# A change to a kernel

A Trainium2 kernel in raw Bass. Each change is traced through the code before it is run; then its result is given, and at the end why.

## The inputs

From the reference program:

~~~python
kernel_name = 'mk_cond_seq_d2_seqx_r4_5a59b3'
~~~

The reference program's inputs, by name, type and shape:

~~~text
x: float32 [16, 256, 256]
cond_1024: float32 [16, 256]
fside_BxSxS_0: float32 [16, 256, 256]
mask_BxS_bk0: bool [16, 256]
L0_cond_sigmas: float32 [8, 1]
L0_cond_center_shift: float32 [8, 1]
L0_cond_gamma: float32 [256]
L0_cond_beta: float32 [256]
L1_cond_attn_norm_w: float32 [256]
L1_cond_qkv_w: float32 [768, 256]
L1_cond_qkv_b: float32 [768]
L1_cond_out_w: float32 [256, 256]
L1_cond_out_b: float32 [256]
L1_cond_film_w: float32 [512, 256]
L1_cond_film_b: float32 [512]
L1_cond_sq_norm_w: float32 [256]
L1_cond_s_norm_w: float32 [256]
L1_cond_mha_in_w: float32 [768, 256]
L1_cond_mha_in_b: float32 [768]
L1_cond_mha_out_w: float32 [256, 256]
L1_cond_mha_out_b: float32 [256]
L1_cond_gate_w: float32 [256, 512]
L1_cond_gate_b: float32 [256]
L1_cond_ffn_norm_w: float32 [256]
L1_cond_gu_w: float32 [2048, 256]
L1_cond_gu_b: float32 [2048]
L1_cond_down_w: float32 [256, 1024]
L1_cond_down_b: float32 [256]
~~~

## The kernel

This version passes the check below. Parts that the changes do not touch are left out, as marked.

~~~python
import math
from contextlib import ExitStack
import numpy as np
import concourse.bass as bass
from concourse import mybir
F32 = mybir.dt.float32
U8 = mybir.dt.uint8
ALU = mybir.AluOpType
ACT = mybir.ActivationFunctionType
AX = mybir.AxisListType
P = 128
B = 16
L = 256
C = 256
KN = 8
TAPS = 15
NT = 2
# ... lines 18 to 22 left out
NPAIR = KN // 2
# ... lines 24 to 28 left out
def shape_tables():
# ... lines 30 to 50 left out
    out = {"t_F": F, "t_FT": F.T, "t_W": W, "t_taps": taps, "t_avg": avg, "t_eye": np.eye(P),
           "t_cos": rope(c16), "t_sin": rope(s16)}
    return {n: np.ascontiguousarray(a.astype(np.float32)) for n, a in out.items()}
def tiles(v):
    return v.rearrange("(t p) n -> p t n", p=P)
def at(b, per, n):
    return b * per + n
def build(nc, d, out):
    with ExitStack() as ctx:
        psum = ctx.enter_context(nc.psum_tensor("bank", [P, 8 * 512], F32))
        ps = [psum[:, 512 * i:512 * (i + 1)] for i in range(8)]
        def sb(name, shape, dt=F32):
# ... lines 63 to 69 stand in the diff
        QR = sb("QR", [P, NT, B])
        qg = sb("qg", [P, NT, B])
        RG = sb("RG", [P, L])
        BP = sb("BP", [P, L])
        filmG = sb("filmG", [P, NT, B])
        filmS = sb("filmS", [P, NT, B])
        keybias = sb("keybias", [P, NT, B])
        vrow = sb("vrow", [P, B])
        w_qkv = sb("w_qkv", [P, NT, 3 * L])
        w_out = sb("w_out", [P, NT, L])
        w_min = sb("w_min", [P, NT, 3 * L])
        w_mout = sb("w_mout", [P, NT, L])
        w_gate = sb("w_gate", [P, 4, L])
        w_gu = sb("w_gu", [P, NT, 2 * HID])
        w_down = sb("w_down", [P, MT, L])
# ... lines 85 to 93 left out
        n_s = sb("n_s", [P, NT])
        n_ffn = sb("n_ffn", [P, NT])
        mhalf = sb("mhalf", [P, NT])
        weights_in = sem("weights_in")
        layer1 = [(w_qkv[:], tiles(d["qkv_wT"])), (w_out[:], tiles(d["out_wT"])),
                  (w_min[:], tiles(d["mha_in_wT"])), (w_mout[:], tiles(d["mha_out_wT"])),
                  (w_gate[:], tiles(d["gate_wT"])), (w_gu[:], tiles(d["gu_wT"])),
                  (w_down[:], tiles(d["down_wT"])),
# ... lines 102 to 105 left out
                  (n_s[:], d["s_norm_w"]), (n_ffn[:], d["ffn_norm_w"])]
        with ExitStack() as first_ctx:
            def sb1(name, shape, dt=F32):
# ... lines 109 to 114 stand in the diff
            avg = sb1("avg", [P, P])
            q16 = sb1("q16", [B, L])
# ... lines 117 to 128 left out
            sT8 = sb1("sT8", [P, NT, KN, B])
# ... lines 130 to 143 left out
            half = sb1("half", [P, P + 1])
            mf = sb1("mf", [B, C])
# ... lines 146 to 152 stand in the diff
            tables_in = sem1("tables_in")
            x_in = [sem1(f"x_in{i}") for i in range(2)]
            xT_ps, xT_sb, blur_in = sem1("xT_ps"), sem1("xT_sb"), sem1("blur_in")
            D_ps, D_sb = sem1("D_ps"), sem1("D_sb")
            consts = sem1("consts")
            q_ps, q_sb, qr_ps, qr_sb = sem1("q_ps"), sem1("q_sb"), sem1("qr_ps"), sem1("qr_sb")
            film_ps, film_th = sem1("film_ps"), sem1("film_th")
            mask_ok, maskT_ps, maskT_sb = sem1("mask_ok"), sem1("maskT_ps"), sem1("maskT_sb")
            q8_sb, s_sb, sb_ps = sem1("q8_sb"), sem1("s_sb"), sem1("sb_ps")
            step = sem1("step")
            gz_ok, ge_ok = sem1("gz_ok"), sem1("ge_ok")
            blur_ok, blurT_ps, blurT_sb = sem1("blur_ok"), sem1("blurT_ps"), sem1("blurT_sb")
            V_ps, at0_ok, mean_ps = sem1("V_ps"), sem1("at0_ok"), sem1("mean_ps")
            prod_ok, root_ok, th_ok = sem1("prod_ok"), sem1("root_ok"), sem1("th_ok")
# ... lines 167 to 173 stand in the diff
                     (avg[:], d["t_avg"]), (m8[:], d["mask"]),
                     (gamma[:], d["gamma"]), (beta[:], d["beta"]),
                     (n_attn[:], d["attn_norm_w"]), (filmW[:], tiles(d["film_wT"])),
# ... lines 177 to 180 left out
            def _(sp):
                for dst, src in small[0::2]:
                    sp.dma_start(dst, src).then_inc(tables_in, 16)
                for s in range(2):
                    sp.dma_start(xb[:, s], tiles(d["x"][s])).then_inc(x_in[s], 16)
                with sp.Fori(0, B // 2 - 1) as two:
# ... lines 187 to 192 stand in the diff
                    pool.dma_start(sig[i * B:(i + 1) * B, :],
                                   d["sigmas"][i].partition_broadcast(B)).then_inc(blur_in, 16)
# ... lines 195 to 204 left out
            def _(act):
# ... lines 206 to 209 left out
                for ft in range(NT):
                    nc.scalar.activation(film[:, 0, ft, :], ps[6][:, ft * B:(ft + 1) * B], ACT.Tanh,
                                         bias=filmB[:, ft:ft + 1]).then_inc(film_th, 1)
                for ft in range(NT):
                    a = nc.scalar.activation(filmS[:, ft, :], ps[6][:, (2 + ft) * B:(3 + ft) * B], ACT.Identity,
                                             bias=filmB[:, 2 + ft:3 + ft])
                a.then_inc(film_th, 1)
                act.wait_ge(gz_ok, 1)
                nc.scalar.activation(g[:], g[:], ACT.Exp, scale=-0.5, accum_out=gs[:, 3:4]).then_inc(ge_ok, 1)
                with act.Fori(0, B // 2) as two:
                    for s in range(2):
                        act.wait_ge(xT_ps, two * 2 + s + 1)
                        for lt in range(NT):
                            nc.scalar.activation(xT[:, bass.ds(two * 2 + s, 1), lt, :], ps[s][:, lt * C:(lt + 1) * C], ACT.Copy,
                                                 accum_out=csum[:, lt, bass.ds(two * 2 + s, 1)]).then_inc(xT_sb, 1)
# ... lines 225 to 227 left out
                nc.scalar.activation(w[:], w[:], ACT.Tanh, scale=0.05).then_inc(th_ok, 1)
                with act.Fori(0, B) as b:
# ... lines 230 to 242 stand in the diff
                for lt in range(NT):
                    m = nc.tensor.transpose(ps[7][:, lt * B:(lt + 1) * B], q16[:, lt * P:(lt + 1) * P], eye[0:B, 0:B])
                m.then_inc(q_ps, 1)
                pe.wait_ge(mask_ok, 1)
                for t in range(NT):
                    m = nc.tensor.transpose(ps[5][:, t * B:(t + 1) * B], mf[:, t * P:(t + 1) * P], eye[0:B, 0:B])
                m = nc.tensor.matmul(ps[5][:, 2 * B:3 * B], allpad[:, 1:2].broadcast_to([B, P]), eye[0:B, 0:B],
# ... lines 250 to 252 left out
                for mt in range(4):
                    for kt in range(NT):
                        m = nc.tensor.matmul(ps[6][:, mt * B:(mt + 1) * B], filmW[:, kt, mt * P:(mt + 1) * P],
                                             qT[:, kt, :], start=(kt == 0), stop=(kt == 1))
# ... lines 257 to 277 left out
                def spectrum_x(s, batch):
                    pe.wait_ge(xT_sb, batch * 2 + 6)
                    pe.wait_ge(D_sb, batch + 1)
# ... lines 281 to 316 left out
                with pe.Fori(0, B) as b:
                    for pr in range(NPAIR):
                        pe.wait_ge(E_ok, at(b, NPAIR, pr + 1))
                        for lt in range(NT):
                            pe.wait_ge(abs_ok, at(b, 8, 2 * pr + lt + 1))
# ... lines 322 to 324 left out
                            m.then_inc(y_ps, 1)
                pe.wait_ge(bn_ok, 2)
                for n in range(2):
                    for lt in range(NT):
                        m = nc.tensor.matmul(ps[4 + n][:, lt * P:(lt + 1) * P],
                                             st[:, 5 + n, lt:lt + 1].broadcast_to([P, P]), eye[:],
# ... lines 331 to 333 left out
            def _(dve):
# ... lines 335 to 338 left out
                    dve.wait_ge(step, n[0])
                dve.sem_inc(D_sb, 2)
# ... lines 341 to 347 stand in the diff
                link(nc.vector.tensor_scalar(allpad[:, 1:2], allpad[:, 0:1], -1.0, 1.0, ALU.mult, ALU.add))
                nc.vector.tensor_scalar(mf[:], mf[:], allpad[:, 1:2], NEG, ALU.mult, ALU.mult).then_inc(mask_ok, 1)
# ... lines 350 to 355 left out
                nc.vector.tensor_copy(QR[:], ps[4][:, 0:2 * B]).then_inc(qr_sb, 1)
                dve.wait_ge(film_th, 3)
                link(nc.vector.tensor_scalar(film[:, 1], film[:, 0], 0.1, 1.0, ALU.mult, ALU.add))
# ... lines 359 to 361 left out
                for lt in range(NT):
                    v = nc.vector.tensor_copy(qT8[:, lt], qT[:, lt, :].unsqueeze(1).broadcast_to([P, KN, B]))
                v.then_inc(q8_sb, 1)
                dve.wait_ge(blur_in, 16 * 2 * KN)
# ... lines 366 to 442 left out
                nc.vector.tensor_copy(wT[:, 0], ps[3][:, 0:P]).then_inc(wT_sb, 1)
                nc.vector.tensor_copy(wT[:, 1], ps[3][:, P:2 * P]).then_inc(wT_sb, 1)
# ... lines 445 to 447 left out
                def spectrum(b, pr, batch):
                    dve.wait_ge(y_ps, at(b, 8, 2 * pr + 2))
                    for kt in range(NT):
                        for j in range(2):
                            e = nc.vector.tensor_scalar(
                                E[:, pr % 2, kt, j, :], D[:, bass.ds(batch, 1), kt, :],
                                wT[:, kt, 2 * pr + j, bass.ds(batch, 1)], QR[:, kt, bass.ds(batch, 1)],
                                ALU.mult, ALU.add)
                    e.then_inc(E_ok, 1)
                def turn(b, last=False):
                    for pr in range(NPAIR):
                        if pr < NPAIR - 1:
                            spectrum(b, pr + 1, b)
# ... lines 461 to 467 stand in the diff
                                in1=xT[:, bass.ds(b, 1), lt, :].broadcast_to([P, 2, C]),
                                op0=ALU.mult, op1=ALU.add,
                                accum_out=sums[:, lt, bass.ds(b * NPAIR + pr, 1)]).then_inc(o_ok, 1)
                spectrum(0, 0, 0)
# ... lines 472 to 478 stand in the diff
                nc.vector.tensor_scalar(st[:, 0, :], st[:, 0, :], 1.0 / N, None, ALU.mult)
                link(nc.vector.tensor_scalar(st[:, 1, :], st[:, 1, :], 1.0 / N, BN_EPS, ALU.mult, ALU.add))
# ... lines 481 to 487 left out
                for lt in range(NT):
                    nc.vector.tensor_scalar(qg[:, lt, :], qT[:, lt, :], st[:, 5, lt:lt + 1], None, ALU.mult)
# ... lines 490 to 495 left out
        with ExitStack() as second_ctx:
            def sb2(name, shape, dt=F32):
                return second_ctx.enter_context(nc.sbuf_tensor(name, shape, dt))
            def sem2(name):
# ... lines 500 to 508 stand in the diff
            qgs = sb2("qgs", [P, NT])
            QGB = sb2("QGB", [P, L])
            score = sb2("score", [P, NT, KN])
# ... lines 512 to 541 left out
            orec = sb2("orec", [P, 4, NT * 4])
            O = sb2("O", [P, NT, L])
# ... lines 544 to 552 stand in the diff
            poolstep = sem2("poolstep")
            ms_ok = [sem2(f"ms_ok{i}") for i in range(4)]
            mse_ok = [sem2(f"mse_ok{i}") for i in range(4)]
            rs_ok = [sem2(f"rs_ok{i}") for i in range(4)]
            kb_ok, mobv_ok, tok0b_ok, tok2b_ok = sem2("kb_ok"), sem2("mobv_ok"), sem2("tok0b_ok"), sem2("tok2b_ok")
            srcT_ps, srcT_ok, kv_ps, kv_ok = sem2("srcT_ps"), sem2("srcT_ok"), sem2("kv_ps"), sem2("kv_ok")
            X1_ok, X1T_ps, X1T_ok = sem2("X1_ok"), sem2("X1T_ps"), sem2("X1T_ok")
            qkv_ps, qk_ok, v_ok, rsin_ok, rcos_ok, qp_ok = (sem2(n) for n in
                ("qkv_ps", "qk_ok", "v_ok", "rsin_ok", "rcos_ok", "qp_ok"))
            QKT_ps, QKT_ok = sem2("QKT_ps"), sem2("QKT_ok")
            S_ps, max_ok, qmax_ps, qmax_ok, St_ps, Pt_ok, O_ps = (sem2(n) for n in
                ("S_ps", "max_ok", "qmax_ps", "qmax_ok", "St_ps", "Pt_ok", "O_ps"))
            Oh_ok, Og_ps, div_ok, O_ok = (sem2(n) for n in
                ("Oh_ok", "Og_ps", "div_ok", "O_ok"))
            OT_ps, OT_ok = sem2("OT_ps"), sem2("OT_ok")
            att_ps, tok1_ok, tok1T_ps, tok1T_ok = sem2("att_ps"), sem2("tok1_ok"), sem2("tok1T_ps"), sem2("tok1T_ok")
            X2T_ok, cq_ps, cq_ok = sem2("X2T_ok"), sem2("cq_ps"), sem2("cq_ok")
            upd_ps, upd_ok, updT_ps, updT_ok = sem2("upd_ps"), sem2("upd_ok"), sem2("updT_ps"), sem2("updT_ok")
            gate_ps, z_ok, zt_ok, tok2_ok = sem2("gate_ps"), sem2("z_ok"), sem2("zt_ok"), sem2("tok2_ok")
            X3_ok, X3T_ps, X3T_ok = sem2("X3_ok"), sem2("X3T_ps"), sem2("X3T_ok")
            gu_ps, act_ok, prod2_ok, hid_ok, down_ps, res_ok = (sem2(n) for n in
                ("gu_ps", "act_ok", "prod2_ok", "hid_ok", "down_ps", "res_ok"))
            clear_ok = sem2("clear_ok")
            NG = 8
            NW = 16
            FIRST_MIX_BANKS = (0, 1, 2, 3, 0, 1, 2, 3)
            MIX_BANKS = (5, 6, 7, 7, 7, 6, 7, 1)
            OUT_BANKS, QUERY_BANKS, MOUT_BANKS, GATE_BANKS = (2, 0), (2, 1), (2, 1), (3, 0)
            HEAD_BANKS = (4, 5, 6, 7)
            def after(b):
                return (b + 1) % B
            def turned(engine, t, e):
                def places(v, odd):
                    return v[:, t, :].rearrange("p (n e) -> p n e", e=2)[:, :, odd]
                return engine.tensor_tensor(places(QKr, e), places(QK, 1 - e), places(rope_sin, e), ALU.mult)
# ... lines 588 to 608 stand in the diff
                nc.gpsimd.memset(QP[:], 0.0).then_inc(poolstep, 1)
                for a in range(2):
# ... lines 611 to 613 left out
                nc.gpsimd.memset(QP[:, :, H:2 * H, MAX_COL:MAX_COL + 1], 1.0).then_inc(pads_ok, 1)
                nc.gpsimd.memset(QP[:, :, 0:H, ONE_COL:ONE_COL + 1], 1.0).then_inc(pads_ok, 1)
# ... lines 616 to 633 stand in the diff
                    nb = b + 1
                    pool.wait_ge(tok0_ok, b + 1)
                    nc.gpsimd.tensor_tensor(tok0b[:], tok0[:], b_out[:].unsqueeze(1).broadcast_to([P, NT, L]),
                                            ALU.add).then_inc(tok0b_ok, 1)
                    pool.wait_ge(rope_in, 32)
# ... lines 639 to 643 left out
                    for t in range(NT):
                        c = nc.gpsimd.tensor_copy(
# ... lines 646 to 663 stand in the diff
                    mean_to_rstd(nb, 1)
            @block.scalar
            def _(act):
                def squares_of(n, t, ready=None):
                    for tt in range(NT):
                        if ready:
# ... lines 670 to 686 stand in the diff
                        a_ = nc.scalar.activation(score[:, ct, :], score[:, ct, :], ACT.Exp, bias=smax[:, ct:ct + 1],
                                                  accum_out=ssum[:, ct:ct + 1])
                    a_.then_inc(sexp_ok, 1)
                def heads_T_out(b, a):
                    for g4 in range(4):
                        act.wait_ge(QKT_ps, at(b, 8, 4 * a + g4 + 1))
                        nc.scalar.activation(QKT[:, g4, :], ps[HEAD_BANKS[g4]][:], ACT.Copy).then_inc(QKT_ok, 1)
                def maxima_out(b, a, g):
                    act.wait_ge(qmax_ps, at(b, NG, 4 * a + g + 1))
                    nc.scalar.activation(QKT[:, g, 0:C], ps[4][:, 0:C], ACT.Copy).then_inc(qmax_ok, 1)
                def exponents(b, a, g, pair):
                    act.wait_ge(St_ps, at(b, NW, 8 * a + 2 * g + pair + 1))
                    if g >= 2 and pair == 0:
                        act.wait_ge(O_ps, at(b, NG, 4 * a + g - 1))
                    nc.scalar.activation(Pt[:, g % 2, 2 * pair:2 * pair + 2].rearrange("p j t c -> p (j t c)"),
                                         psum[:, 4 * 512:6 * 512], ACT.Exp).then_inc(Pt_ok, 1)
                def values_out(b, a, g):
                    act.wait_ge(O_ps, at(b, NG, 4 * a + g + 1))
                    nc.scalar.activation(Oh[:, g % 2], ps[6][:, 0:C], ACT.Copy).then_inc(Oh_ok, 1)
                def attention(b, a, early, between):
# ... lines 707 to 711 left out
                    for g in range(1, 4):
                        early(g)
                        maxima_out(b, a, g)
                        values_out(b, a, g - 1)
                        exponents(b, a, g, 0)
# ... lines 717 to 748 stand in the diff
                            for ft in range(NT):
                                s_ = nc.scalar.activation(srcT[:, ft, :], ps[7][:, ft * C:(ft + 1) * C], ACT.Copy,
                                                          scale=n_s[:, ft:ft + 1])
                            s_.then_inc(srcT_ok, 1)
# ... lines 753 to 762 stand in the diff
                    act.wait_ge(tok1T_ps, b + 1)
                    for ft in range(NT):
                        a_ = nc.scalar.activation(XT[:, ft, :], ps[5][:, ft * C:(ft + 1) * C], ACT.Copy,
# ... lines 766 to 780 stand in the diff
                    act.wait_ge(updT_ps, b + 1)
                    nc.scalar.activation(updT[:], ps[5][:], ACT.Copy).then_inc(updT_ok, 1)
# ... lines 783 to 789 stand in the diff
                                             scale=n_ffn[:, ft:ft + 1]).then_inc(X3T_ok, 1)
                    for m in range(MT):
# ... lines 792 to 794 left out
                        nc.scalar.activation(th[:, m % 2, :], ps[m % 4][:, 0:C], ACT.Tanh, scale=0.5,
                                             bias=b_guh[:, m:m + 1])
                        nc.scalar.activation(val[:, m % 2, :], ps[m % 4][:, C:2 * C], ACT.Identity, scale=0.5,
# ... lines 798 to 805 stand in the diff
            @block.tensor
            def _(pe):
                def turn(bank, t, done, ready=None):
                    for tt in range(NT):
                        if ready:
                            pe.wait_ge(ready[0], at(ready[1], NT, tt + 1))
                        for ft in range(NT):
                            m = nc.tensor.transpose(ps[bank][:, ft * C + tt * P:ft * C + (tt + 1) * P],
                                                    t[:, tt, ft * P:(ft + 1) * P], eye[:])
                    m.then_inc(done, 1)
                def project(bank, col, tt, xT, wt, lo, n):
                    for kt in range(NT):
                        m = nc.tensor.matmul(ps[bank][:, col:col + n], xT[:, kt, tt * P:(tt + 1) * P],
                                             wt[:, kt, lo:lo + n], start=(kt == 0), stop=(kt == NT - 1))
                    return m
                def gain_rows(m):
                    pe.wait_ge(qgs_ok, m + 1)
                    for lt in range(NT):
# ... lines 824 to 838 stand in the diff
                            for tt in range(NT):
                                h0 = part * H + 4 * g4
                                m = nc.tensor.transpose(
                                    ps[HEAD_BANKS[g4]][:, part * C + tt * P:part * C + (tt + 1) * P],
                                    QP[:, tt, h0:h0 + 4, :].rearrange("p h e -> p (h e)"), eye[:])
# ... lines 844 to 873 left out
                def values(b, a, g):
# ... lines 875 to 890 left out
                def attention(b, a, fill):
# ... lines 892 to 898 left out
                    for g in range(1, 4):
                        if g < 3:
                            scores(b, a, g + 1)
                        else:
                            fill("last maxima")
                        turn_maxima(b, a, g)
                        values(b, a, g - 1)
                        scores_T(b, a, g, 0)
                        turn_values(b, a, g - 1)
                        fill("pair", g)
                        scores_T(b, a, g, 1)
                    fill("last exponents")
                    values(b, a, 3)
                    fill("last values")
                    turn_values(b, a, 3)
# ... lines 914 to 934 stand in the diff
                    pe.wait_ge(v_ok, at(b, 2, 2))
                    turn_heads(b, 0)
# ... lines 937 to 984 stand in the diff
                    pe.wait_ge(OT_ok, at(b, 2, 2))
# ... lines 986 to 992 stand in the diff
                                pe.wait_ge(updT_ok, b + 1)
                            xT_ = tok1T if kt < 2 else updT
# ... lines 995 to 1003 stand in the diff
                                pe.wait_ge(hid_ok, at(b, MT, m_ - 3))
                            for part in range(2):
                                for kt in range(NT):
                                    if m_ == 0 and part == 0:
                                        pe.wait_ge(X3T_ok, at(b, NT, kt + 1))
                                    c0 = part * HID + m_ * P
                                    m = nc.tensor.matmul(ps[m_ % 4][:, part * C:(part + 1) * C],
                                                         w_gu[:, kt, c0:c0 + P], XT[:, kt, :],
                                                         start=(kt == 0), stop=(kt == 1))
# ... lines 1013 to 1021 left out
            def _(dve):
                def gain(m, batch):
                    nc.vector.tensor_copy(qgs[:], qg[:, :, bass.ds(batch, 1)]).then_inc(qgs_ok, 1)
# ... lines 1025 to 1027 left out
                def scores_of(m, i):
                    dve.wait_ge(o2_ok, at(m, KN, i + 1))
                    if i == 0:
                        dve.wait_ge(QGB_ok, m + 1)
                    for ct in range(NT):
                        if i >= 1:
                            dve.wait_ge(dot_ok, at(m, NT * KN, NT * (i - 1) + ct + 1))
                        nc.vector.tensor_tensor_reduce(dead[:, ct], o2[:, i, ct, :], QGB[:], 1.0, 0.0, ALU.mult,
                                                       ALU.add, score[:, ct, i:i + 1]).then_inc(dot_ok, 1)
                def scores_max(m):
                    dve.wait_ge(dot_ok, at(m, NT * KN, NT * KN))
                    nc.vector.tensor_reduce(smax[:], score[:], AX.X, ALU.max, negate=True).then_inc(score_ok, 1)
                def weigh(m, i):
# ... lines 1041 to 1043 left out
                    for ct in range(NT):
# ... lines 1045 to 1047 left out
                        else:
                            dve.wait_ge(wsum_ok, at(m, 19, NT * i + ct))
                            nc.vector.scalar_tensor_tensor(out=tok0[:, ct, :], in0=o2[:, i, ct, :],
                                                           scalar=score[:, ct, i:i + 1], in1=tok0[:, ct, :],
                                                           op0=ALU.mult, op1=ALU.add).then_inc(wsum_ok, 1)
                def normalise(m):
                    for ct in range(NT):
                        dve.wait_ge(wsum_ok, at(m, 19, 16 + ct))
# ... lines 1056 to 1059 left out
                    nc.vector.tensor_tensor(tok0[:], tok0[:], BP[:].unsqueeze(1).broadcast_to([P, NT, L]),
                                            ALU.add).then_inc(tok0_ok, 1)
# ... lines 1062 to 1068 left out
                def kv_out(b, tt):
# ... lines 1070 to 1073 left out
                    nc.vector.scalar_tensor_tensor(
                        out=heads(VP[1][:, tt, 0:H * VW], VW)[:, :, 0:HD], in0=heads(ps[tt][:, L:2 * L]),
                        scalar=rstd[:, 0, tt:tt + 1], in1=heads(b_min[:, 2 * L:3 * L]),
                        op0=ALU.mult, op1=ALU.add).then_inc(kv_ok, 1)
# ... lines 1078 to 1104 left out
                dve.sem_inc(out_done, 16)
                dve.sem_inc(res_ok, 1)
# ... lines 1107 to 1116 left out
                dve.wait_ge(rope_in, 32)
                with dve.Fori(0, B) as b:
                    nb = b + 1
                    gain(nb, after(b))
                    nc.vector.tensor_scalar(mobv[:], b_mout[:], vrow[:, bass.ds(b, 1)], None, ALU.mult).then_inc(mobv_ok, 1)
                    for tt in range(NT):
                        dve.wait_ge(qkv_ps, at(b, 4, 2 * tt + 1))
                        nc.vector.tensor_tensor(QK[:, tt, :], ps[2 * tt][:], b_qkv[:, 0:2 * L], ALU.add).then_inc(qk_ok, 1)
# ... lines 1125 to 1129 left out
                        nc.vector.tensor_tensor(heads(VP[0][:, tt, 0:H * VW], VW)[:, :, 0:HD],
                                                heads(ps[2 * tt + 1][:, 0:L]), heads(b_qkv[:, 2 * L:3 * L]),
                                                ALU.add).then_inc(v_ok, 1)
                    for tt in range(NT):
                        dve.wait_ge(rcos_ok, at(b, 2, tt + 1))
                        dve.wait_ge(rsin_ok, at(b, 2, tt + 1))
                        nc.vector.tensor_tensor(QP[:, tt, :, 0:HD], heads(QKc[:, tt, :]), heads(QKr[:, tt, :]),
                                                ALU.add).then_inc(qp_ok, 1)
# ... lines 1138 to 1148 left out
                    for tt in range(NT):
                        dve.wait_ge(att_ps, at(b, 2, tt + 1))
                        nc.vector.tensor_tensor(tok1[:, tt, :], ps[OUT_BANKS[tt]][:, 0:L], tok0b[:, tt, :],
                                                ALU.add).then_inc(tok1_ok, 1)
# ... lines 1153 to 1155 left out
                    for tt in range(NT):
                        dve.wait_ge(cq_ps, at(b, 2, tt + 1))
                        nc.vector.scalar_tensor_tensor(
                            out=QP[:, tt, 0:H, 0:HD], in0=heads(ps[QUERY_BANKS[tt]][:, 0:L]),
                            scalar=rq[:, tt:tt + 1], in1=heads(b_min[:, 0:L]), op0=ALU.mult,
                            op1=ALU.add).then_inc(cq_ok, 1)
# ... lines 1162 to 1166 left out
                    for tt in range(NT):
                        dve.wait_ge(upd_ps, at(b, 2, tt + 1))
                        nc.vector.scalar_tensor_tensor(out=upd[:, tt, :], in0=ps[MOUT_BANKS[tt]][:, 0:L],
                                                       scalar=vrow[:, bass.ds(b, 1)], in1=mobv[:],
                                                       op0=ALU.mult, op1=ALU.add).then_inc(upd_ok, 1)
                    scores_of(nb, 6)
                    for tt in range(NT):
                        dve.wait_ge(gate_ps, at(b, 2, tt + 1))
                        nc.vector.tensor_tensor(z[:, tt, :], ps[GATE_BANKS[tt]][:, 0:L], b_gate[:],
                                                ALU.add).then_inc(z_ok, 1)
                        dve.wait_ge(zt_ok, at(b, 2, tt + 1))
                        nc.vector.scalar_tensor_tensor(out=z[:, tt, :], in0=z[:, tt, :], scalar=1.0, in1=upd[:, tt, :],
                                                       op0=ALU.add, op1=ALU.mult).then_inc(step2, 1)
                        dve.wait_ge(step2, at(b, 3, 2 + tt))
                        nc.vector.scalar_tensor_tensor(out=tok2[:, tt, :], in0=z[:, tt, :], scalar=0.5,
                                                       in1=tok1[:, tt, :], op0=ALU.mult, op1=ALU.add).then_inc(tok2_ok, 1)
                        dve.wait_ge(tok2_ok, at(b, 2, tt + 1))
                        nc.vector.tensor_tensor_reduce(X[:, tt, :], tok2[:, tt, :], tok2[:, tt, :], 1.0 / L, RMS_EPS,
                                                       ALU.mult, ALU.add, mse[:, 3, tt:tt + 1]).then_inc(mse_ok[3], 1)
# ... lines 1186 to 1191 left out
                    for m in range(MT):
                        dve.wait_ge(act_ok, at(b, MT, m + 1))
                        nc.vector.scalar_tensor_tensor(out=th[:, m % 2, :], in0=th[:, m % 2, :], scalar=1.0,
                                                       in1=val[:, m % 2, :], op0=ALU.add, op1=ALU.mult).then_inc(prod2_ok, 1)
                        dve.wait_ge(prod2_ok, at(b, MT, m + 1))
                        nc.vector.scalar_tensor_tensor(out=hid[:, m, :], in0=ps[m % 4][:, 0:C], scalar=b_gu[:, m:m + 1],
                                                       in1=th[:, m % 2, :], op0=ALU.add, op1=ALU.mult).then_inc(hid_ok, 1)
# ... lines 1199 to 1206 left out
                    dve.wait_ge(out_done, at(b, 16, 16))
# ... lines 1208 to 1240 left out
~~~

## The check

Each version is built for the chip and then run in the instruction-level simulator with its race detector on. The run must end, and the outputs must be finite and agree with the reference within bounds. A version can fail by a data race, a semaphore race, a deadlock, NaN or inf, wrong values, a read of memory that it has not written, or a refusal by the build. The simulator fills memory that was never written with NaN and refuses most reads of bytes that still belong to an earlier tile. The race detector takes semaphore waits and drains, with what follows from them, as order. Queue order serves between TensorE's matmuls and transposes, except in the row-tile case below; on another engine it does not order a compute instruction's write after an earlier compute instruction's read, whatever the distance. It also counts as data races, when nothing orders them, two engines on one PSUM bank and 32-partition quadrant, reads included; two matmuls from different row tiles of one tiling mode into one bank and quadrant; and two Pool instructions in which different Q7 cores both read or both write the same 16 partitions, the cores being counted from each operand's start partition. A wait on an engine's compute instruction covers its earlier compute instructions. Most reads of SBUF or PSUM bytes last written under another tensor's name are refused, padding included.

## Change 1, to the kernel above

~~~diff
--- before.py
+++ after.py
@@ -63,7 +63,7 @@
             return ctx.enter_context(nc.sbuf_tensor(name, shape, dt))
         def sem(name):
             return ctx.enter_context(nc.semaphore(name))
-        D = sb("D", [P, B, NT, C])
+        stored = nc.dram_tensor("stored", (B, 2 * NPAIR, P, 2 * C), F32).ap()
         Fm = sb("Fm", [P, NT, L])
         eye = sb("eye", [P, P])
         wT = sb("wT", [P, NT, KN, B])
@@ -109,6 +109,7 @@
                 return first_ctx.enter_context(nc.sbuf_tensor(name, shape, dt))
             def sem1(name):
                 return first_ctx.enter_context(nc.semaphore(name))
+            D = sb1("D", [P, B, NT, C])
             FT = sb1("FT", [P, NT, L])
             Wt = sb1("Wt", [P, NT, L])
             taps = sb1("taps", [P, TAPS])
@@ -146,7 +147,8 @@
             allpad = sb1("allpad", [B, 2])
             film = sb1("film", [P, 2, NT, B])
             E = sb1("E", [P, 2, NT, 2, C])
-            o = sb1("o", [P, 4, 2, C])
+            o = sb1("o", [P, 2 * NPAIR, 2, C])
+            squared = sb1("squared", [P, 2, 2, C])
             sums = sb1("sums", [P, NT, B * NPAIR])
             squares = sb1("squares", [P, NT, B * NPAIR])
             st = sb1("st", [P, 8, NT])
@@ -167,7 +169,8 @@
             w_ok, wT_ps, wT_sb = sem1("w_ok"), sem1("wT_ps"), sem1("wT_sb")
             E_ok = sem1("E_ok")
             y_ps, o_ok = sem1("y_ps"), sem1("o_ok")
-            abs_ok, o_free = sem1("abs_ok"), sem1("o_free")
+            o_out = [sem1(f"o_out{n}") for n in range(2 * NPAIR)]
+            abs_ok, sq_ok = sem1("abs_ok"), sem1("sq_ok")
             var_ok, rstd_ok, bn_ok, bn_ps = sem1("var_ok"), sem1("rstd_ok"), sem1("bn_ok"), sem1("bn_ps")
             small = [(q16[:], d["cond"]), (eye[:], d["t_eye"]), (FT[:], tiles(d["t_FT"])),
                      (Fm[:], tiles(d["t_F"])), (Wt[:], tiles(d["t_W"])), (taps[:], d["t_taps"]),
@@ -187,6 +190,12 @@
                     for s in range(2):
                         sp.wait_ge(xT_ps, two * 2 + s + 1)
                         sp.dma_start(xb[:, s], tiles(d["x"][two * 2 + (s + 2)])).then_inc(x_in[s], 16)
+                with sp.Fori(0, B) as b:
+                    for n in range(2 * NPAIR):
+                        sp.wait_ge(o_ok, at(b, 8, n + 1))
+                        sp.dma_start(stored[b, n], o[:, n].rearrange("p j c -> p (j c)")).then_inc(o_out[n], 16)
+                for n in range(2 * NPAIR):
+                    sp.wait_ge(o_out[n], 16 * (B + 1))
             @block.gpsimd
             def _(pool):
                 for i in range(KN):
@@ -230,13 +239,14 @@
                     for n in range(2 * NPAIR + 1):
                         if n < 2 * NPAIR:
                             act.wait_ge(y_ps, at(b, 8, n + 1) + 4)
-                            act.wait_ge(o_free, at(b, 8, n + 1))
-                            nc.scalar.activation(o[:, n % 4], ps[n % 4][:], ACT.Abs).then_inc(abs_ok, 1)
+                            act.wait_ge(o_out[n], at(b, 16, 16))
+                            nc.scalar.activation(o[:, n], ps[n % 4].rearrange("p (j c) -> p j c", j=2),
+                                                 ACT.Abs).then_inc(abs_ok, 1)
                         if n >= 1:
                             act.wait_ge(o_ok, at(b, 8, n))
                             nc.scalar.activation(
-                                o[:, (n - 1) % 4], o[:, (n - 1) % 4], ACT.Square,
-                                accum_out=squares[:, (n - 1) % 2, bass.ds(b * NPAIR + (n - 1) // 2, 1)]).then_inc(o_free, 1)
+                                squared[:, n % 2], o[:, n - 1], ACT.Square,
+                                accum_out=squares[:, (n - 1) % 2, bass.ds(b * NPAIR + (n - 1) // 2, 1)]).then_inc(sq_ok, 1)
             @block.tensor
             def _(pe):
                 pe.wait_ge(tables_in, ALL_TABLES)
@@ -341,7 +351,8 @@
                 dve.sem_inc(xT_sb, 4)
                 dve.sem_inc(y_ps, 4)
                 dve.sem_inc(abs_ok, 4)
-                dve.sem_inc(o_free, 4)
+                for i in range(2 * NPAIR):
+                    dve.sem_inc(o_out[i], 16)
                 dve.wait_ge(tables_in, ALL_TABLES)
                 link(nc.vector.tensor_copy(mf[:], m8[:]))
                 link(nc.vector.tensor_reduce(allpad[:, 0:1], mf[:], AX.X, ALU.min))
@@ -461,7 +472,7 @@
                         elif not last:
                             spectrum(b + 1, 0, b + 1)
                         for lt in range(NT):
-                            slot = 2 * (pr % 2) + lt
+                            slot = 2 * pr + lt
                             dve.wait_ge(abs_ok, at(b, 8, 2 * pr + lt + 1) + 4)
                             nc.vector.scalar_tensor_tensor(
                                 out=o[:, slot], in0=o[:, slot], scalar=1.0,
@@ -472,7 +483,7 @@
                 with dve.Fori(0, B - 1) as b:
                     turn(b)
                 turn(B - 1, last=True)
-                dve.wait_ge(o_free, 4 + 8 * B)
+                dve.wait_ge(sq_ok, 8 * B)
                 N = float(B * C * KN)
                 nc.vector.tensor_reduce(st[:, 0, :], sums[:], AX.X, ALU.add)
                 link(nc.vector.tensor_reduce(st[:, 1, :], squares[:], AX.X, ALU.add))
@@ -500,9 +511,8 @@
                 return second_ctx.enter_context(nc.semaphore(name))
             rope_cos = sb2("rope_cos", [P, NT, 2 * L])
             rope_sin = sb2("rope_sin", [P, NT, 2 * L])
-            x2 = sb2("x2", [P, NT, L])
             src = sb2("src", [P, NT, L])
-            E2 = sb2("E2", [P, 4, NT, C])
+            oT = sb2("oT", [P, NPAIR, NT, 2, C])
             o2 = sb2("o2", [P, KN, NT, L])
             dead = sb2("dead", [P, NT, L])
             deadA = sb2("deadA", [P, NT, L])
@@ -544,9 +554,10 @@
             OT = sb2("OT", [P, NT, C])
             th = sb2("th", [P, 2, C])
             val = sb2("val", [P, 2, C])
-            rope_in, x2_in, src_in, out_done = sem2("rope_in"), sem2("x2_in"), sem2("src_in"), sem2("out_done")
+            rope_in, src_in, out_done = sem2("rope_in"), sem2("src_in"), sem2("out_done")
+            oT_in = [sem2(f"oT_in{i}") for i in range(NPAIR)]
             pads_ok, qgs_ok, QGB_ps, QGB_ok = sem2("pads_ok"), sem2("qgs_ok"), sem2("QGB_ps"), sem2("QGB_ok")
-            E2_ok, y2_ps, abs2_ok, o2_ok = sem2("E2_ok"), sem2("y2_ps"), sem2("abs2_ok"), sem2("o2_ok")
+            y2_ps, o2_ok = sem2("y2_ps"), sem2("o2_ok")
             dot_ok, score_ok, sexp_ok = sem2("dot_ok"), sem2("score_ok"), sem2("sexp_ok")
             wsum_ok, tok0_ok = sem2("wsum_ok"), sem2("tok0_ok")
             step2 = sem2("step2")
@@ -588,21 +599,31 @@
             block = second_ctx.enter_context(nc.Block())
             @block.sync
             def _(sp):
-                sp.dma_start(x2[:], tiles(d["x"][0])).then_inc(x2_in, 16)
+                def load_o(batch, pr):
+                    sp.dma_start(oT[:, pr].rearrange("p t j c -> p t (j c)"),
+                                 stored[batch, 2 * pr:2 * pr + 2].rearrange("t p n -> p t n")).then_inc(oT_in[pr], 16)
+                for pr in range(NPAIR):
+                    load_o(0, pr)
                 sp.dma_start(src[:], tiles(d["fside"][0])).then_inc(src_in, 16)
                 sp.dma_start(rope_cos[:], tiles(d["t_cos"])).then_inc(rope_in, 16)
                 sp.dma_start(rope_sin[:], tiles(d["t_sin"])).then_inc(rope_in, 16)
-                sp.wait_ge(o2_ok, KN)
-                sp.dma_start(x2[:], tiles(d["x"][1])).then_inc(x2_in, 16)
+                for pr in range(NPAIR):
+                    sp.wait_ge(y2_ps, 2 * pr + 2)
+                    load_o(1, pr)
                 with sp.Fori(0, B) as b:
+                    for pr in range(2):
+                        sp.wait_ge(y2_ps, at(b + 1, KN, 2 * pr + 2))
+                        load_o(after(b + 1), pr)
                     sp.wait_ge(kv_ok, at(b, 2, 2))
                     sp.dma_start(src[:], tiles(d["fside"][after(b)])).then_inc(src_in, 16)
-                    sp.wait_ge(o2_ok, at(b + 1, KN, KN))
-                    sp.dma_start(x2[:], tiles(d["x"][after(b + 1)])).then_inc(x2_in, 16)
+                    for pr in range(2, NPAIR):
+                        sp.wait_ge(y2_ps, at(b + 1, KN, 2 * pr + 2))
+                        load_o(after(b + 1), pr)
                     sp.wait_ge(res_ok, b + 2)
                     sp.dma_start(tiles(out[b]), res[:]).then_inc(out_done, 16)
                 sp.wait_ge(src_in, 16 * (B + 1))
-                sp.wait_ge(x2_in, 16 * (B + 2))
+                for pr in range(NPAIR):
+                    sp.wait_ge(oT_in[pr], 16 * (B + 2))
                 sp.wait_ge(out_done, 16 * B + 16)
             @block.gpsimd
             def _(pool):
@@ -616,18 +637,11 @@
                 for a in range(2):
                     ones_v = VP[a][:, :, 0:H * VW].rearrange("p t (h e) -> p t h e", e=VW)[:, :, :, ONE_COL:VW]
                     nc.gpsimd.memset(ones_v, 1.0).then_inc(pads_ok, 1)
-                def add_x(m, i):
-                    if i == 0:
-                        pool.wait_ge(x2_in, at(m, 16, 16))
-                    pool.wait_ge(abs2_ok, at(m, KN, i + 1))
-                    nc.gpsimd.tensor_tensor(o2[:, i], o2[:, i], x2[:], ALU.add).then_inc(o2_ok, 1)
                 def mean_to_rstd(m, n):
                     pool.wait_ge(ms_ok[n], at(m, 2, 2))
                     nc.gpsimd.tensor_tensor(mse[:, n], ms[:, n], rms_eps[:], ALU.add).then_inc(mse_ok[n], 1)
                     pool.wait_ge(mse_ok[n], m + 1)
                     nc.gpsimd.tensor_tensor(rstd[:, n], mse[:, n], mhalf[:], ALU.pow).then_inc(rs_ok[n], 1)
-                for i in range(KN):
-                    add_x(0, i)
                 pool.wait_ge(pads_ok, 5)
                 mean_to_rstd(0, 1)
                 with pool.Fori(0, B) as b:
@@ -646,18 +660,12 @@
                             QP[:, t, H:2 * H, ONE_COL:ONE_COL + 1],
                             keybias[:, t, bass.ds(b, 1)].unsqueeze(1).broadcast_to([P, H, 1]))
                     c.then_inc(kb_ok, 1)
-                    for i in range(3):
-                        add_x(nb, i)
                     mean_to_rstd(b, 0)
-                    add_x(nb, 3)
                     mean_to_rstd(b, 2)
-                    for i in range(4, 7):
-                        add_x(nb, i)
                     for tt in range(NT):
                         pool.wait_ge(mse_ok[3], at(b, 2, tt + 1))
                         nc.gpsimd.tensor_tensor(rstd[:, 3, tt:tt + 1], mse[:, 3, tt:tt + 1], mhalf[:, tt:tt + 1],
                                                 ALU.pow).then_inc(rs_ok[3], 1)
-                    add_x(nb, 7)
                     pool.wait_ge(tok2_ok, at(b, 2, 2))
                     nc.gpsimd.tensor_tensor(tok2b[:], tok2[:], b_down[:].unsqueeze(1).broadcast_to([P, NT, L]),
                                             ALU.add).then_inc(tok2b_ok, 1)
@@ -670,17 +678,10 @@
                             act.wait_ge(ready[0], at(ready[1], NT, tt + 1))
                         nc.scalar.activation(deadA[:, tt], t[:, tt, :], ACT.Square, scale=L ** -0.5,
                                              accum_out=ms[:, n, tt:tt + 1]).then_inc(ms_ok[n], 1)
-                def spectrum(m, batch, i, first=False):
-                    if not first:
-                        act.wait_ge(y2_ps, at(m, KN, i - 3))
-                    for kt in range(NT):
-                        e = nc.scalar.activation(E2[:, i % 4, kt, :], D[:, bass.ds(batch, 1), kt, :], ACT.Identity,
-                                                 scale=wT[:, kt, i, bass.ds(batch, 1)],
-                                                 bias=QR[:, kt, bass.ds(batch, 1)])
-                    e.then_inc(E2_ok, 1)
-                def abs_y(m, i, bank):
+                def o_out_of(m, i, bank):
                     act.wait_ge(y2_ps, at(m, KN, i + 1))
-                    nc.scalar.activation(o2[:, i], ps[bank][:], ACT.Abs).then_inc(abs2_ok, 1)
+                    nc.scalar.activation(o2[:, i], ps[bank].rearrange("p (t l) -> p t l", t=NT),
+                                         ACT.Copy).then_inc(o2_ok, 1)
                 def softmax_kernels(m):
                     act.wait_ge(score_ok, m + 1)
                     for ct in range(NT):
@@ -717,32 +718,26 @@
                         between(g)
                         exponents(b, a, g, 1)
                     values_out(b, a, 3)
-                for i in range(-4, KN):
-                    if i >= 0:
-                        abs_y(0, i, FIRST_MIX_BANKS[i])
-                    if 0 <= i + 4 < KN:
-                        spectrum(0, 0, i + 4, first=(i < 0))
-                for i in range(4):
-                    spectrum(1, 1, i)
+                for i in range(KN):
+                    o_out_of(0, i, FIRST_MIX_BANKS[i])
                 softmax_kernels(0)
                 act.wait_ge(tok0_ok, 1)
                 squares_of(1, tok0)
                 with act.Fori(0, B) as b:
-                    nb, nxt, nxt2 = b + 1, after(b), after(b + 1)
+                    nb = b + 1
                     act.wait_ge(X1T_ps, b + 1)
                     for ft in range(NT):
                         a_ = nc.scalar.activation(XT[:, ft, :], ps[4][:, ft * C:(ft + 1) * C], ACT.Identity,
                                                   scale=filmG[:, ft, bass.ds(b, 1)], bias=filmS[:, ft, bass.ds(b, 1)])
                     a_.then_inc(X1T_ok, 1)
                     for i in range(2):
-                        abs_y(nb, i, MIX_BANKS[i])
+                        o_out_of(nb, i, MIX_BANKS[i])
                     heads_T_out(b, 0)
                     def self_early(g):
                         if g == 0:
-                            spectrum(nb, nxt, 4)
-                            abs_y(nb, 2, MIX_BANKS[2])
+                            o_out_of(nb, 2, MIX_BANKS[2])
                         if g == 3:
-                            abs_y(nb, 3, MIX_BANKS[3])
+                            o_out_of(nb, 3, MIX_BANKS[3])
                     def self_between(g):
                         if g == 0:
                             act.wait_ge(srcT_ps, b + 1)
@@ -753,10 +748,8 @@
                         if g == 1:
                             act.wait_ge(src_in, at(b, 16, 16))
                             squares_of(0, src)
-                        if g in (2, 3):
-                            spectrum(nb, nxt, g + 3)
                     attention(b, 0, self_early, self_between)
-                    abs_y(nb, 4, MIX_BANKS[4])
+                    o_out_of(nb, 4, MIX_BANKS[4])
                     act.wait_ge(OT_ps, at(b, 2, 1))
                     nc.scalar.activation(OT[:], ps[4], ACT.Copy).then_inc(OT_ok, 1)
                     squares_of(2, tok1, ready=(tok1_ok, b))
@@ -766,15 +759,13 @@
                                                   scale=n_sq[:, ft:ft + 1])
                     a_.then_inc(X2T_ok, 1)
                     nc.scalar.activation(tok1T[:], ps[5][:], ACT.Copy).then_inc(tok1T_ok, 1)
-                    abs_y(nb, 5, MIX_BANKS[5])
+                    o_out_of(nb, 5, MIX_BANKS[5])
                     heads_T_out(b, 1)
                     def cross_early(g):
                         if g == 0:
-                            spectrum(nb, nxt, 7)
-                            abs_y(nb, 6, MIX_BANKS[6])
+                            o_out_of(nb, 6, MIX_BANKS[6])
                     def cross_between(g):
-                        if g in (1, 2):
-                            spectrum(b + 2, nxt2, g - 1)
+                        pass
                     attention(b, 1, cross_early, cross_between)
                     act.wait_ge(OT_ps, at(b, 2, 2))
                     nc.scalar.activation(OT[:], ps[4], ACT.Copy).then_inc(OT_ok, 1)
@@ -783,7 +774,7 @@
                     for tt in range(NT):
                         act.wait_ge(z_ok, at(b, 2, tt + 1))
                         nc.scalar.activation(z[:, tt, :], z[:, tt, :], ACT.Tanh, scale=0.5).then_inc(zt_ok, 1)
-                    abs_y(nb, 7, MIX_BANKS[7])
+                    o_out_of(nb, 7, MIX_BANKS[7])
                     act.wait_ge(X3T_ps, b + 1)
                     for ft in range(NT):
                         nc.scalar.activation(XT[:, ft, :], ps[7][:, ft * C:(ft + 1) * C], ACT.Copy,
@@ -798,8 +789,6 @@
                                              bias=b_guh[:, MT + m:MT + m + 1]).then_inc(act_ok, 1)
                         if m == 0:
                             softmax_kernels(nb)
-                        if m in (2, 4):
-                            spectrum(b + 2, nxt2, m // 2 + 1)
                         if m == 6:
                             act.wait_ge(tok0_ok, nb + 1)
                             squares_of(1, tok0)
@@ -824,15 +813,13 @@
                         i_ = nc.tensor.matmul(ps[4][:, lt * P:(lt + 1) * P], qgs[:, lt:lt + 1].broadcast_to([P, P]),
                                               eye[:], start=True, stop=True)
                     i_.then_inc(QGB_ps, 1)
-                def mix(m, i, bank, halves=(0, 1)):
-                    pe.wait_ge(E2_ok, at(m, KN, i + 1))
-                    for ct in halves:
-                        for kt in range(NT):
-                            i_ = nc.tensor.matmul(ps[bank][:, ct * L:(ct + 1) * L],
-                                                  E2[:, i % 4, kt, ct * P:(ct + 1) * P], Fm[:, kt, :],
-                                                  start=(kt == 0), stop=(kt == 1))
-                    if ct == 1:
-                        i_.then_inc(y2_ps, 1)
+                def turn_o(m, i, bank):
+                    pe.wait_ge(oT_in[i // 2], at(m, 16, 16))
+                    for ct in range(NT):
+                        for lt in range(NT):
+                            i_ = nc.tensor.transpose(ps[bank][:, ct * L + lt * P:ct * L + (lt + 1) * P],
+                                                     oT[:, i // 2, lt, i % 2, ct * P:(ct + 1) * P], eye[:])
+                    i_.then_inc(y2_ps, 1)
                 def turn_heads(b, a):
                     for g4 in range(4):
                         for part in range(2):
@@ -914,21 +901,21 @@
                 gain_rows(0)
                 for i in range(KN):
                     if i >= 4:
-                        pe.wait_ge(abs2_ok, i - 3)
-                    mix(0, i, FIRST_MIX_BANKS[i])
+                        pe.wait_ge(o2_ok, i - 3)
+                    turn_o(0, i, FIRST_MIX_BANKS[i])
                 with pe.Fori(0, B) as b:
                     nb = b + 1
                     pe.wait_ge(X1_ok, b + 1)
                     turn(4, X, X1T_ps)
-                    mix(nb, 0, MIX_BANKS[0])
+                    turn_o(nb, 0, MIX_BANKS[0])
                     pe.wait_ge(X1T_ok, b + 1)
                     for tt in range(NT):
                         project(2 * tt, 0, tt, XT, w_qkv, 0, 2 * L).then_inc(qkv_ps, 1)
                         project(2 * tt + 1, 0, tt, XT, w_qkv, 2 * L, L).then_inc(qkv_ps, 1)
                     gain_rows(nb)
                     pe.wait_ge(res_ok, b + 1)
-                    mix(nb, 1, MIX_BANKS[1])
-                    pe.wait_ge(abs2_ok, at(nb, KN, 2))
+                    turn_o(nb, 1, MIX_BANKS[1])
+                    pe.wait_ge(o2_ok, at(nb, KN, 2))
                     pe.wait_ge(QGB_ok, nb + 1)
                     pe.wait_ge(qp_ok, at(b, 2, 2))
                     pe.wait_ge(kb_ok, b + 1)
@@ -937,48 +924,43 @@
                     def self_fill(where, g=None):
                         if where == "first maxima":
                             pe.wait_ge(QKT_ok, at(b, NG, 4))
-                            mix(nb, 2, MIX_BANKS[2])
+                            turn_o(nb, 2, MIX_BANKS[2])
                         if (where, g) == ("pair", 0):
-                            pe.wait_ge(abs2_ok, at(nb, KN, 3))
+                            pe.wait_ge(o2_ok, at(nb, KN, 3))
                             pe.wait_ge(src_in, at(b, 16, 16))
                             turn(7, src, srcT_ps)
                         if (where, g) == ("pair", 1):
                             pe.wait_ge(srcT_ok, b + 1)
-                            mix(nb, 3, MIX_BANKS[3], halves=(0,))
-                        if (where, g) == ("pair", 2):
-                            mix(nb, 3, MIX_BANKS[3], halves=(1,))
+                            turn_o(nb, 3, MIX_BANKS[3])
                         if where == "last maxima":
                             pe.wait_ge(max_ok, at(b, NG, 4))
                             project(0, 0, 0, srcT, w_min, L, 2 * L).then_inc(kv_ps, 1)
                         if (where, g) == ("pair", 3):
-                            pe.wait_ge(abs2_ok, at(nb, KN, 4))
-                            mix(nb, 4, MIX_BANKS[4], halves=(0,))
+                            pe.wait_ge(o2_ok, at(nb, KN, 4))
+                            turn_o(nb, 4, MIX_BANKS[4])
                         if where == "last exponents":
                             project(1, 0, 1, srcT, w_min, L, 2 * L).then_inc(kv_ps, 1)
-                        if where == "last values":
-                            mix(nb, 4, MIX_BANKS[4], halves=(1,))
                     attention(b, 0, self_fill)
                     pe.wait_ge(O_ok, at(b, NG, 4))
                     turn(4, O, OT_ps)
-                    mix(nb, 5, MIX_BANKS[5], halves=(0,))
+                    turn_o(nb, 5, MIX_BANKS[5])
                     pe.wait_ge(OT_ok, at(b, 2, 1))
                     pe.wait_ge(kv_ok, at(b, 2, 1))
                     for tt in range(NT):
                         project(OUT_BANKS[tt], 0, tt, OT, w_out, 0, L).then_inc(att_ps, 1)
                     turn(5, tok1, tok1T_ps, ready=(tok1_ok, b))
-                    mix(nb, 5, MIX_BANKS[5], halves=(1,))
                     pe.wait_ge(X2T_ok, b + 1)
                     pe.wait_ge(kv_ok, at(b, 2, 2))
                     for tt in range(NT):
                         project(QUERY_BANKS[tt], 0, tt, XT, w_min, 0, L).then_inc(cq_ps, 1)
                     pe.wait_ge(cq_ok, at(b, 2, 2))
-                    pe.wait_ge(abs2_ok, at(nb, KN, 6))
+                    pe.wait_ge(o2_ok, at(nb, KN, 6))
                     pe.wait_ge(tok1T_ok, b + 1)
                     turn_heads(b, 1)
                     def cross_fill(where, g=None):
                         if where == "first maxima":
                             pe.wait_ge(QKT_ok, at(b, NG, 8))
-                            mix(nb, 6, MIX_BANKS[6])
+                            turn_o(nb, 6, MIX_BANKS[6])
                     attention(b, 1, cross_fill)
                     pe.wait_ge(O_ok, at(b, NG, 8))
                     turn(4, O, OT_ps)
@@ -986,7 +968,7 @@
                     for tt in range(NT):
                         project(MOUT_BANKS[tt], 0, tt, OT, w_mout, 0, L).then_inc(upd_ps, 1)
                     turn(5, upd, updT_ps, ready=(upd_ok, b))
-                    pe.wait_ge(abs2_ok, at(nb, KN, 7))
+                    pe.wait_ge(o2_ok, at(nb, KN, 7))
                     for tt in range(NT):
                         for kt in range(4):
                             if (tt, kt) == (0, 2):
@@ -995,9 +977,9 @@
                             m = nc.tensor.matmul(ps[GATE_BANKS[tt]][:, 0:L], xT_[:, kt % 2, tt * P:(tt + 1) * P],
                                                  w_gate[:, kt, :], start=(kt == 0), stop=(kt == 3))
                         m.then_inc(gate_ps, 1)
-                    mix(nb, 7, MIX_BANKS[7])
+                    turn_o(nb, 7, MIX_BANKS[7])
                     turn(7, X, X3T_ps, ready=(X3_ok, b))
-                    pe.wait_ge(abs2_ok, at(nb, KN, 8))
+                    pe.wait_ge(o2_ok, at(nb, KN, 8))
                     for m_ in range(MT + 2):
                         if m_ < MT:
                             if m_ >= 4:
~~~

### Trace

**Step 1. The hunks in order.**
- 63: D leaves the outer context. DRAM `stored` (16, 8, 128, 512) appears.
- 109: D becomes an sb1 tensor.
- 146: `o` grows from 4 to 8 slots, and `squared` [P,2,2,C] is new.
- 167: eight semaphores `o_out` plus `sq_ok` replace `o_free`.
- 187: SP stores every `o[:, n]` to `stored[b, n]`, then waits for all stores.
- 230: Abs uses slot n under `o_out[n]`, and Square writes `squared[:, n % 2]`.
- 341: DVE presets each `o_out` to 16.
- 461, 472: the DVE slot is 2*pr+lt, and the final wait is `sq_ok` 8*B.
- 500, 544: x2 and E2 go, along with E2_ok, abs2_ok and x2_in. oT and `oT_in[4]` come.
- 588: SP loads oT by pair, gated on `y2_ps`.
- 616, 646: Pool loses `add_x`.
- 670 to 798: ACT loses `spectrum`, and `abs_y` becomes `o_out_of` (a copy into o2).
- 824 to 995: on PE, `mix` becomes `turn_o`, the halves are merged, and abs2_ok waits become o2_ok waits.

**Step 2. Is the stored data in the right layout?** Slot n = 2*pr+lt holds partition l of half lt, with columns (j, c). DVE makes it |y| plus xT. `load_o` puts `stored[batch, 2*pr:2*pr+2]` at `oT[:, pr, t, j, c]`, so t is lt. `turn_o` transposes `oT[:, i // 2, lt, i % 2, ct*P:...]` into columns ct*L+lt*P. Each bank then holds rows c and columns (ct, l), which is o2's [ct, l] for kernel i = 2pr+j. This is the quantity that `|y|` plus x2 gave before.

**Step 3. Phase 1 semaphores.** ACT waits `o_out[n]` for 16b+16. At b=0 the preset of 16 meets it. At b=1 it needs 32, the preset plus store 0. At b=15 it needs 256. Store b cannot be issued before `o_ok` 8b+n+1, which follows that Abs, so no later increment can fill an earlier wait. The full 16 per DMA means that its data has landed, as the Trainium skill states under why a DMA increments by 16. SP ends on 16*17 = 272 = 16+16*16. SP's x loads come first and depend only on `xT_ps`, so the stores hold nothing up.

**Step 4. ACT overwrites slots that its own Square read. Is that ordered, now that ACT waits on no Square semaphore?** Queue order does not serve. Square of slot 0 runs at n=1 of trip b. Abs n=2 follows it and increments `abs_ok`. DVE waits on that and increments `o_ok` to 8b+3, which ACT waits for at n=3. A wait on Abs 2 covers the earlier Square, so Abs(b+1, 0) is ordered. Square of slot 7 (n=8) precedes Abs(b+1, 0). ACT's `o_ok` wait at n=1 of trip b+1 covers it, before Abs(b+1, 7). The path through DVE closes this.

**Step 5. `squared` is rewritten every second Square.** The write at n=4 follows `o_ok` for slot 3, whose DVE op waited Abs 3, which is behind the Square of n=2. Across trips, n=7 and then n=1 share half 1. The n=1 wait on `o_ok` 8(b+1)+1 depends on Abs(b+1, 0), issued later than n=7. Both are ordered. The accumulators go to distinct columns, and `sq_ok` 128 = 8*16 covers them all.

**Step 6. Banks and operands in phase 1.** Abs reads ps[n % 4] as [P,2,256] fp32 into SBUF, legal for ScalarE. DVE waits `abs_ok` at 8b+n+1+4, matching the preset of 4. Its slot 2pr+lt equals n.

**Step 7. Space.** Phase 1 grows by 8 KiB (o) and 4 KiB (squared). D is 32 KiB and was already counted there. Phase 2 loses 32+2+8 KiB and gains 16. The declarations are partly left out. The large printed ones (D 32, o 16, E 8, weights) and a 32 KiB xT suggest a phase 1 sum well below 208 KiB, though no exact total can be formed.

**Step 8. Across the two contexts.** SP waits for all stores before its first block ends, then issues the loads itself, so `stored` is ordered. No printed second-phase line still names D, x2 or E2. oT is written under its own name before any read.

**Step 9. oT reuse.** Load m=1 of pair pr waits `y2_ps` 2pr+2, the odd transpose of m=0. In trip b, load m=b+2 waits 8(b+1)+2pr+2, the end of `turn_o` m=b+1 for that pair. `turn_o(m)` waits `oT_in` 16m+16, so one load per semaphore is in flight. Batches are 0, 1, then (b+2)%16. At b=15 it loads batch 1. In all 18 loads match 16*(B+2).

**Step 10. Could SP stall the ring?** In trip b it waits y2 for kernels 1 and 3, then kv_ok, 5, 7, then res_ok. PE reaches turns 1 and 3 before the kv projections, 7 before the gate's successor work, and then the result. The src for trip b was loaded in trip b-1 and is present for `srcT`. Trip b's own turns use loads issued in trip b-1 or the prologue. No cycle appears.

**Step 11. Banks under the merged halves.** Turn 3 fills bank 7 at pair 1 after srcT_ok. Turn 4 fills bank 7 at pair 3 after o2_ok 8nb+4. Turn 5 fills bank 6 where its first half already went, after O_ok 4. Turn 6 takes bank 7 after QKT_ok 8, with o2_ok 6 already passed. Turn 7 takes bank 1 after upd_ok. Later users wait o2_ok 2, 3, 6, 7 and 8. PE order covers PE against PE.

**Step 12. Which orders did the removed waits carry?** PE's E2_ok waits covered ACT reads. The bank reads are now covered by updT_ok (bank 5), o2_ok, QKT_ok and X1T_ok. At b=0, X1T_ok follows the prologue copies from banks 0 to 3. The `spectrum` waits on y2_ps lagged behind ones that ACT had already passed.

**Step 13. Does DVE lose an order with Pool, as o2_ok was a Pool increment?** Pool's reads of tok0, QK and mse have tok0b_ok, rsin_ok and rs_ok. The DVE lines that would wait tok0b_ok are left out. Pool's overwrites of tok0b and of rstd rows 0, 2 and 3 come after `tok0_ok` b+1; that of rstd row 1 comes after the `tok2_ok` wait of trip b.

**Step 14. o2 overwrites.** `o_out_of(nb, 0)` follows ACT's wait on tok0_ok for the previous mix, after every DVE read of o2. The shapes [P,2,256] agree, and DVE waits o2_ok from ACT.

**Step 15. Weighing.** No fault was found. The riskiest new access is Abs overwriting `o[:, n]`. It is closed by `act.wait_ge(o_out[n], at(b, 16, 16))` for the store, and by the wait on `o_ok` behind a later Abs for the Square. Left open are the exact space sum and the unseen tok0b_ok wait. The forecast is a pass.

Verdict before the run: it passes the check (chance of passing: 84 in 100).

### Result

The version passed the check. It also gave the right result on a Trainium2 chip.

## Why change 1 passed

A near version failed with a semaphore race:

~~~text
SemaphoreRace: Activation (I-300) waits for semaphore $140 o_out >= 144, which can be met by SP (I-102) (incremented it to 144) and also by SP (I-158) (incremented it to 256): on hardware the wait may pass after either.
~~~

From that version to this one:

~~~diff
--- before.py
+++ after.py
@@ -169,5 +169,6 @@
             w_ok, wT_ps, wT_sb = sem1("w_ok"), sem1("wT_ps"), sem1("wT_sb")
             E_ok = sem1("E_ok")
-            y_ps, o_ok, o_out = sem1("y_ps"), sem1("o_ok"), sem1("o_out")
+            y_ps, o_ok = sem1("y_ps"), sem1("o_ok")
+            o_out = [sem1(f"o_out{n}") for n in range(2 * NPAIR)]
             abs_ok, sq_ok = sem1("abs_ok"), sem1("sq_ok")
             var_ok, rstd_ok, bn_ok, bn_ps = sem1("var_ok"), sem1("rstd_ok"), sem1("bn_ok"), sem1("bn_ps")
@@ -193,6 +194,7 @@
                     for n in range(2 * NPAIR):
                         sp.wait_ge(o_ok, at(b, 8, n + 1))
-                        sp.dma_start(stored[b, n], o[:, n].rearrange("p j c -> p (j c)")).then_inc(o_out, 16)
-                sp.wait_ge(o_out, 16 * 8 * (B + 1))
+                        sp.dma_start(stored[b, n], o[:, n].rearrange("p j c -> p (j c)")).then_inc(o_out[n], 16)
+                for n in range(2 * NPAIR):
+                    sp.wait_ge(o_out[n], 16 * (B + 1))
             @block.gpsimd
             def _(pool):
@@ -238,5 +240,5 @@
                         if n < 2 * NPAIR:
                             act.wait_ge(y_ps, at(b, 8, n + 1) + 4)
-                            act.wait_ge(o_out, at(b, 8 * 16, 16 * (n + 1)))
+                            act.wait_ge(o_out[n], at(b, 16, 16))
                             nc.scalar.activation(o[:, n], ps[n % 4].rearrange("p (j c) -> p j c", j=2),
                                                  ACT.Abs).then_inc(abs_ok, 1)
@@ -350,5 +352,6 @@
                 dve.sem_inc(y_ps, 4)
                 dve.sem_inc(abs_ok, 4)
-                dve.sem_inc(o_out, 16 * 8)
+                for i in range(2 * NPAIR):
+                    dve.sem_inc(o_out[i], 16)
                 dve.wait_ge(tables_in, ALL_TABLES)
                 link(nc.vector.tensor_copy(mf[:], m8[:]))
~~~

The riskiest place is slot reuse in `o`: `ACT.Abs` overwrites `o[:, n]` while eight stores may still be reading slots. The kernel gives each slot its own semaphore, preset to 16, and ACT waits `act.wait_ge(o_out[n], at(b, 16, 16))`. At b=1 it needs 32, the preset plus the whole first store of that slot. The second store of that slot waits on `o_ok`, which follows this very Abs, so only one store per semaphore can be in flight and no later increment can fill the wait.

The near version shared one `o_out`, preset to 128. Its wait `at(b, 8 * 16, 16 * (n + 1))` asks for 144 at b=1, n=0: one store completed. Up to eight stores can be outstanding then. The message names SP I-102 bringing it to 144 and SP I-158 to 256, likely the first and eighth stores (128 + 8*16), so the value did not say which slot was free.

The rule comes from the message and from the Trainium skill's DMA page: two DMAs in flight must not share a semaphore when a wait counts only one of them, because completion is not FIFO per issuing engine and engine increments mix. The near version on a chip is not run.

The trace in hindsight. The forecast was right. Step 3 decided it: one store per `o_out[n]`, 32 at b=1, 256 at b=15 and 272 at the end all recount. Step 9 applies the same argument to `oT_in`, with 18 loads and 288. Step 7 rested on left-out declarations and an assumed size for `xT`; the build settles that the space suffices. Step 13 left the `tok0b_ok` wait unseen; the simulator pass settles that its detector finds no race there.

To carry over. When several stores from different buffer slots are in flight at once and another engine waits before reusing a slot, check that every increment the wait does not count is ordered after the wait or after the increments it counts, as here, where each slot has its own semaphore and its next store cannot be issued until that wait has passed.
